# A change to a kernel

A Trainium2 kernel in Tile. Each change is traced through the code before it is run; then its result is given, and at the end why.

## The inputs

From the reference program:

~~~python
kernel_name = 'mk_prb_d2_jaxref_r4_b881b1'
~~~

The reference program's inputs, by name, type and shape:

~~~text
L0_attn_x: float32 [2, 2048, 256]
L0_attn_W_in: float32 [768, 256]
L0_attn_W_out: float32 [256, 256]
L0_attn_W_g1: float32 [128, 256]
L0_attn_W_g2: float32 [256, 128]
L0_attn_ln_w: float32 [256]
L0_ffn_weight: float32 [256, 256]
L0_ffn_bias: float32 [256]
L1_attn_Wq: float32 [256, 256]
L1_attn_bq: float32 [256]
L1_attn_Wk: float32 [256, 256]
L1_attn_bk: float32 [256]
L1_attn_Wv: float32 [256, 256]
L1_attn_bv: float32 [256]
L1_attn_Wf: float32 [256, 256]
L1_attn_bf: float32 [256]
L1_ffn_gate_W: float32 [8, 256]
L1_ffn_W_gate: float32 [8, 1024, 256]
L1_ffn_W_up: float32 [8, 1024, 256]
L1_ffn_W_down: float32 [8, 256, 1024]
~~~

## The kernel

This version passes the check below. Parts that the changes do not touch are left out, as marked.

~~~python
import math
from collections import deque
from contextlib import ExitStack
from functools import partial
from types import SimpleNamespace
import numpy as np
import concourse.bass as bass
import concourse.tile as tile
from concourse import bass_isa, mybir
from concourse._compat import with_exitstack
F32 = mybir.dt.float32
BF16 = mybir.dt.bfloat16
# ... lines 13 to 17 left out
P = 128
B, N, E = 2, 2048, 256
NT = B * N // P
TPB = N // P
ST = 512
NSTRIP = B * N // ST
HG = 2
# ... lines 25 to 29 left out
QT = 256
# ... lines 31 to 39 left out
NFULL = (2 * B * N + NE * (BS // 2 - 1)) // BS
# ... lines 41 to 67 left out
class LayerNorm:
# ... lines 69 to 74 left out
    def see(self, src, first, begin=lambda ins: ins):
# ... lines 76 to 79 left out
        for i in range(n):
            self.nc.vector.bn_aggr(self.mv[:, first + i, :], st[:, i, :])
    def apply(self, dst, src, eps=LN_EPS):
# ... lines 83 to 87 left out
        for i in range(4):
            nc.vector.tensor_scalar(
                dst[:, i, :], src[:, i, :], mv[:, i, 0:1], rstd[:, i : i + 1],
                ALU.subtract, ALU.mult,
# ... lines 92 to 113 left out
def mx_steps(nc, pool, src, v, scales, pin=lambda ins: ins, begin=lambda ins: ins):
# ... lines 115 to 133 left out
    nc.vector.scalar_tensor_tensor(nr, pw, 1.5 * 2.0**20, r, ALU.mult, ALU.subtract)
# ... lines 135 to 299 left out
class Projections:
# ... lines 301 to 330 left out
    def queries_keys(self, s, xT, pool, psum, mm):
# ... lines 332 to 334 left out
        for j in range(2):
            for g in range(2):
# ... lines 337 to 350 left out
                squares.append(square)
        return squares
    def greatest(self, s, squares, psum, mm):
        ps = psum.tile([P, ST], F32, tag="mm", name="norm_ps")
# ... lines 355 to 378 left out
def layer0(ctx, tc, a, acc, spans, c, operands, projections, besides):
# ... lines 380 to 385 left out
    ps_s = ctx.enter_context(tc.tile_pool(name="l0ps_s", bufs=2, space=PSUM))
    def mm(*args, **kwargs):
        tc.keep_in_program_order(nc.tensor.matmul(*args, **kwargs))
# ... lines 389 to 410 left out
    sums = load("sums", early(2, P), a["sums"], nc.scalar)
# ... lines 412 to 454 left out
    class Strip:
        def __init__(self, s):
# ... lines 457 to 459 left out
            self.first = s % (NSTRIP // B) == 0
            self.last = (s + 1) % (NSTRIP // B) == 0
# ... lines 462 to 499 left out
        def quantise(self, begin=lambda ins: ins):
# ... lines 501 to 503 left out
            for i in range(2):
                v = p1.tile([P, 2 * E], F32, tag="mx_v", name="mx_v", bufs=2)
                self.xd.append(v.rearrange("p (c e) -> p c e", e=E))
# ... lines 507 to 512 left out
        def queries_begin(self):
            self.q = p2.tile([P, HG, ST], F32, tag="q", name="q")
            found = []
            for h in range(HG):
# ... lines 517 to 526 left out
                found.append((ps, ls))
            self.found = []
            for h, (ps, ls) in enumerate(found):
                cs = ps_m.tile([P, 4, P], F32, tag="mm", name="c_ps")
                for n in range(4):
                    mm(
                        cs[:, n, :], lhsT=self.soft[:, n, h * P : (h + 1) * P], rhs=sums[:, 0, :],
# ... lines 534 to 539 left out
                self.found.append((ps, ls, cs))
        def queries_end(self):
            for h, (ps, ls, cs) in enumerate(self.found):
                arg = p2.tile([P, 4, P], F32, tag="arg", name="arg")
                tc.keep_in_program_order(nc.vector.tensor_tensor(arg, cs, ls, ALU.subtract))
# ... lines 545 to 552 left out
        def keys(self):
            self.kt = p2.tile([P, 4, E], F32, tag="kt", name="kt", bufs=1)
            for n2 in range(2):
                ps = ps_m.tile([P, 2, E], F32, tag="mm", name="k_ps")
                for n in range(2):
                    mm(
                        ps[:, n, :], lhsT=sums[:, 1, :], rhs=self.soft[:, 2 * n2 + n, :],
# ... lines 560 to 562 left out
                nc.vector.tensor_tensor(
                    part, ps, self.logit[:, 2 * n2 : 2 * n2 + 2, :], ALU.subtract
# ... lines 565 to 630 left out
        def keep(self, n):
            nonlocal kept
            if not (self.last and n == 3):
# ... lines 634 to 636 left out
        def chunk(self, n):
            nonlocal state, kept
            both = ps_s.tile([P, 2, HG, P], F32, tag="sm", name="o_ds_ps")
            o_ps, ds_ps = both[:, 0, :, :], both[:, 1, :, :]
            none = self.first and n == 0
            final = self.last and n == 3
# ... lines 643 to 685 left out
        def sum_up(self):
            self.norm = LayerNorm(nc, p2, expo, "2")
            for n2 in range(2):
                ps = ps_m.tile([P, 2, E], F32, tag="mm", name="y_ps")
# ... lines 690 to 740 left out
        after = strips[s + 1] if s + 1 < NSTRIP else None
        later = strips[s + 2] if s + 2 < NSTRIP else None
        before = strips[s - 1] if s else None
# ... lines 744 to 809 left out
def general_layer0(ctx, tc, a, acc, xn2T, la, c):
# ... lines 811 to 817 left out
    ps_s = ctx.enter_context(tc.tile_pool(name="l0ps_s", bufs=2, space=PSUM))
# ... lines 819 to 847 left out
        ps = ps_m.tile([P, 2, P], F32, tag="mm", name="wtr")
# ... lines 849 to 854 left out
    for s in range(NSTRIP):
# ... lines 856 to 893 left out
        ps = ps_m.tile([P, ST], F32, tag="mm", name="g1_ps")
# ... lines 895 to 991 left out
        for c2 in range(2):
            ps = ps_m.tile([P, 2, E], F32, tag="mm", name="y_ps")
# ... lines 994 to 1023 left out
class Sinkhorn:
    def __init__(self, nc, pool, psum, la, ones_mat):
        self.nc, self.pool, self.psum, self.la, self.ones_mat = nc, pool, psum, la, ones_mat
# ... lines 1027 to 1032 left out
    def take(self, t, axis):
        t = t.unsqueeze(axis).to_broadcast([P, NT, NE])
        self.nc.vector.tensor_tensor(self.la, self.la, t, ALU.subtract)
    def rows(self):
# ... lines 1037 to 1039 left out
        first = self.done == 0
        if first:
# ... lines 1042 to 1050 left out
        if first:
# ... lines 1052 to 1071 left out
def general_attention(ctx, tc, a, acc, xn2T, la, c, routing):
# ... lines 1073 to 1077 left out
    ps_o = ctx.enter_context(tc.tile_pool(name="l1ps_o", bufs=2, space=PSUM))
# ... lines 1079 to 1099 left out
    for i in range(2):
        t = w.tile([P, 4, HR], F32, tag=f"nmax{i}", name=f"nmax{i}")
        nc.vector.memset(t, 0.0)
        nmax.append(t)
# ... lines 1104 to 1142 left out
    def maxima(g, qt, qa, ka):
        forward = g < NG // 2
        for qs in range(4):
# ... lines 1146 to 1176 left out
            pending.append((qa, q0, nm))
    def attend(g, qt, qa, ka, va):
# ... lines 1179 to 1189 left out
        for n, kb in enumerate(kbs):
# ... lines 1191 to 1213 left out
            late.append((n, kb, c0, c1, pt))
# ... lines 1215 to 1226 left out
    def project_out(b, g, qt, o_sb):
        for q2 in range(2):
            ps = ps_m.tile([P, 2, E], F32, tag="mm", name="y_ps")
# ... lines 1230 to 1272 left out
def by_columns(multiply, out, left, *args, **how):
    for r in range(0, left.shape[1], HR):
        multiply(out[r : r + HR], left[:, r : r + HR], *args, **how)
class DirectSinkhorn:
    def __init__(self, nc, vector, pool, psum, la, pi, grown, ones_mat):
        self.nc, self.vector = nc, vector
        self.pool, self.psum, self.ones_mat = pool, psum, ones_mat
        self.la, self.pi, self.grown = la, pi, grown
    def steps(self):
# ... lines 1282 to 1285 left out
        vector.tensor_tensor(
            self.la, self.la, rmax.unsqueeze(2).to_broadcast(full), ALU.subtract
# ... lines 1288 to 1329 left out
def _units():
    tiles = QT // P
    def pieces_of(way, group, r, qt):
# ... lines 1333 to 1335 left out
        for j in range(1, tiles * (N // QT - 1 - qt if way else qt) + 1):
            width = min(QT, reach - 1 - P * (j - 1))
            if width > 0:
                width = -(-width // 32) * 32
                kb = qt * tiles + tiles - 1 + j if way else qt * tiles - j
                found.append((kb, QT - width if way else 0, width, None))
# ... lines 1342 to 1345 left out
    for r in range(4):
        row = deque()
        for n, ((b, way, qt), group, bank) in enumerate(parts):
            row.append((n, deque(pieces_of(way, group, r, qt))))
        rows.append(row)
    units = []
    done, begun = [[None] * len(parts) for _ in range(4)], set()
    while any(rows):
        this = len(units)
        left, masks = [deque() for _ in range(4)], []
        for r, row in enumerate(rows):
            at = slots = 0
            while row and at < WIDE:
# ... lines 1359 to 1362 left out
                first = (r, n) not in begun
# ... lines 1364 to 1386 left out
                left[r].append((r, *parts[n], kb, q0, q0 + now, at, first, not found))
                if diagonal is not None:
                    m0, m1 = max(diagonal, 0), min(diagonal + P, now)
                    if m0 < m1:
                        masks.append((r, parts[n][0][1], at + m0, m1 - m0, m0 - diagonal))
# ... lines 1392 to 1394 left out
        while any(left):
# ... lines 1396 to 1398 left out
            pieces.append(piece)
        ended = [part for n, part in enumerate(parts)
                 if all(d[n] is not None for d in done) and max(d[n] for d in done) == this]
        units.append((pieces, widths, masks, ended))
# ... lines 1403 to 1406 left out
):
# ... lines 1408 to 1410 left out
    ps_o = ctx.enter_context(tc.tile_pool(name="aps_o", bufs=1, space=PSUM))
# ... lines 1412 to 1424 left out
        ps = ps_m.tile([P, E], F32, tag="mm", name="b_ps")
# ... lines 1426 to 1435 left out
    def decide():
# ... lines 1437 to 1461 left out
        ps = ps_m.tile([1, P + 1], F32, tag="mm", name="d_ps")
# ... lines 1463 to 1469 left out
        both = p2.tile([1, P // 2], F32, tag="dboth", name="dboth")
        vector.tensor_tensor(both, row[:, 0 : P // 2], row[:, P // 2 : P], ALU.mult)
        vector.tensor_scalar(both, both, 0.98 * LIMIT**2, None, ALU.is_le)
        ok = p2.tile([1, 1], F32, tag="dok", name="dok")
        vector.tensor_reduce(ok, both, AX.X, ALU.min)
# ... lines 1475 to 1494 left out
        ps = ps_m.tile([P, 2, E], F32, tag="mm", name="f_ps")
# ... lines 1496 to 1503 left out
    def scores(pieces, widths):
        pt = p2.tile([P, 4, WIDE], F32, tag="pt", name="pt", bufs=4)
        scs = [ps_m.tile([P, WIDE], F32, tag="mm", name="sc") if width else None for width in widths]
        for r, (b, way, qt), group, bank, kb, q0, q1, at, first, last in pieces:
# ... lines 1508 to 1524 left out
    def weighted_sums(pieces, pt):
        for r, (b, way, qt), group, bank, kb, q0, q1, at, first, last in pieces:
            h, to = group * 4 + r, (1 - group) * QT
            nc.tensor.matmul(
                sums[bank][r * HR : (r + 1) * HR, to + q0 : to + q1],
                lhsT=values[b, way][:, kb, h * VC : h * VC + HR], rhs=pt[:, r, at : at + q1 - q0],
                start=first, stop=last,
            )
    units = _units()
    sums = [ps_o.tile([P, 2 * QT], F32, tag=f"o{n}", name="o_ps") for n in range(2)]
# ... lines 1535 to 1538 left out
    def add_up():
        pieces, pt, ended = waiting.popleft()
        weighted_sums(pieces, pt)
        for step, group, bank in ended:
# ... lines 1543 to 1545 left out
            vector.transpose(
                copies[step][:, group].rearrange("p j c -> p (j c)"), sums[bank][:, part]
            )
            if group:
                if len(chores) > 1:
                    do_chore()
                chores.append(normalise(*step, copies.pop(step)))
# ... lines 1553 to 1567 left out
    def rooms(name, n, shape, dt=F32):
# ... lines 1569 to 1590 left out
        rest = partial(large, "pt", 3)
        by_tile = partial(lambda t: t.rearrange("p (i r) -> p i r", r=P))
        if name == "xT":
            return by_tile(rest()[:, 3 * ST :] if n % 2 else early[:, 0:ST])
        if name == "xt":
            room = early[:, (2 + n % 2) * 2 * P : (3 + n % 2) * 2 * P]
            if n % 4 > 1:
                room = (routing.first, routing.second)[n % 2].rearrange("p t e -> p (t e)")
# ... lines 1599 to 1613 left out
        if name.endswith("_ps"):
            pool, tag = (ps_o, f"o{n % 2}") if name == "y_ps" else (ps_m, "mm")
# ... lines 1616 to 1619 left out
    ahead = experts.todo[0:2]
    for n, (pieces, widths, masks, ended) in enumerate(units):
# ... lines 1622 to 1643 left out
        before = len(chores)
        waiting.append((pieces, pt, ended))
# ... lines 1646 to 1667 left out
class Routing:
    def __init__(self, tc, vector, pool, a, c, group):
# ... lines 1670 to 1680 left out
        self.tri, self.pidx, self.bidx, self.eidx, self.before, self.rows = (
            self.constants.values()
        )
        self.weights = self.rows[:, :, 0:NE]
        self.first, self.second = (
            pool.tile([P, NT, NE], F32, tag=name, name=name) for name in ("first", "second")
# ... lines 1687 to 1694 left out
    def steps(self, pool, psum, pi):
        nc, vector = self.nc, self.vector
        first, second = self.first, self.second
# ... lines 1698 to 1720 left out
        part = tile_("sk_part", [P, NT, NE], tag="sk_part")
        for r, mark, to in ((0, first, self.weights), (1, second, part)):
# ... lines 1723 to 1728 left out
        both = tile_("both", [P, NT, NE], tag="sk_rank")
        vector.tensor_tensor(both, first, second, ALU.add)
        yield
        flat = both.rearrange("p t e -> p (t e)")
# ... lines 1733 to 1738 left out
        vector.tensor_tensor(
            place.rearrange("p t e -> p (t e)"), in_front[:, 0, :],
            upto.rearrange("p t e -> p (t e)"), ALU.subtract,
# ... lines 1742 to 1777 left out
        vector.tensor_tensor(start, end[:, 0, :], full, ALU.subtract)
        vector.tensor_scalar(start, start, float(BS), None, ALU.mult)
        away = tile_("away", [P, NE])
        vector.tensor_tensor(away, end[:, 1, :], small, ALU.subtract)
# ... lines 1782 to 1799 left out
        for to, mark in zip(self.places, (first, second)):
# ... lines 1801 to 1864 left out
    def sends(self):
        gpsimd = InOrder(self.tc, self.nc.gpsimd)
        for t in range(NT):
            for to in self.places:
# ... lines 1869 to 1873 left out
                self.c.sent.append(send.name)
# ... lines 1875 to 1880 left out
                self.tc.add_manual_dep(
# ... lines 1882 to 1885 left out
                    reason="the first waits for the table's rows to be laid",
                )
                yield
class Block:
    def __init__(self, e, n, b):
        self.e, self.n, self.b = e, n, b
        self.tiles, self.rows, self.first = NC, BS, b * BS
# ... lines 1893 to 1907 left out
    def load_places(self):
        self.at = self.e.rooms("at", self.n, [P, NC, RW])
        load = self.e.nc.sync.dma_start(
            out=self.at,
            in_=self.e.c.table[self.first : self.first + self.rows, :].rearrange(
# ... lines 1913 to 1921 left out
        nc, rooms, keep = self.e.nc, self.e.rooms, self.e.tc.keep_in_program_order
        self.to = rooms("to", self.n, [P, NC], I32)
# ... lines 1924 to 1934 left out
    def combine(self, u, part=range(4)):
# ... lines 1936 to 1938 left out
        s1, s2, s4 = (e.rooms("combo", 3 * u + n, [P, ST]) for n in range(3))
        sums = (
            (s1, up[0], up[1], ALU.add), (up[0], gate[0], up[0], ALU.subtract),
            (s2, s1, gate[0], ALU.subtract), (s4, gate[1], s2, ALU.subtract),
        )
        for n in part:
            e.vector.tensor_tensor(*sums[n])
        self.factors[u] = (gate[0], gate[1], s4, up[1], s1, s2, up[0])
    def open_rows(self):
        e, vector = self.e, self.e.vector
        ps = e.rooms("x_ps", self.n, [P, 2 * BS]).rearrange("p (i r) -> p i r", r=P)
# ... lines 1950 to 1954 left out
        vector.tensor_tensor(t, x[:, 1:3, :], x[:, 0:2, :], ALU.subtract)
        vector.tensor_tensor(s[:, 0, :], x[:, 2, :], t[:, 0, :], ALU.subtract)
        vector.tensor_tensor(s[:, 1, :], x[:, 3, :], s[:, 0, :], ALU.subtract)
        x11, x22, x21 = x[:, 0, :], x[:, 2, :], x[:, 3, :]
        self.turned = (x11, x21, x22, s[:, 1, :], t[:, 0, :], s[:, 0, :], t[:, 1, :])
    def hidden(self, others, meanwhile):
        e = self.e
        self.hT = e.rooms("hT", self.n, [P, NFC, BS])
        for u in range(2):
# ... lines 1964 to 1966 left out
            def product(n, ps, first=False, last=False):
                for f in range(4):
                    e.tensor.matmul(
                        ps[:, f, :], lhsT=self.factors[u][n - 1][:, f * P : (f + 1) * P],
                        rhs=self.turned[n - 1], start=first and f == 0, stop=last and f == 3, skip_group_check=True,
                    )
            sg = e.rooms("sg", u, [P, 2, 4, P])
            one, two = (self.hT[:, 4 * u : 4 * u + 4, c * P : (c + 1) * P] for c in range(2))
            product(1, w, first=True)
            e.scalar.copy(sg[:, 0], w)
            product(2, z, first=True, last=True)
# ... lines 1978 to 1980 left out
            product(6, w)
            e.scalar.copy(sg[:, 1], w)
            e.scalar.activation(sg[:, 0], sg[:, 0], AF.Silu)
            product(5, v, first=True)
            next(others, None)
            product(7, w)
# ... lines 1987 to 1991 left out
            product(4, w, last=True)
            e.vector.tensor_tensor(one, sg[:, 0], w, ALU.mult)
            product(3, v, last=True)
# ... lines 1995 to 1998 left out
    def add_rows(self, apart=False):
        y = self.e.rooms("y", self.n, [P, NC, E])
        if apart:
            parts = [self.e.rooms("y_ps", self.n + c, [P, ST])[:, 0:E] for c in range(NC)]
        else:
            ps = self.e.rooms("y_ps", self.n, [P, NC * E]).rearrange("p (c d) -> p c d", c=NC)
# ... lines 2005 to 2010 left out
                    )
                    if n < NFC - 2 or c < NC - 1 and not apart:
                        yield
                if apart and half:
                    self.send(c, parts[c], y, f"block {self.b}")
        if not apart:
            for c in range(NC):
                self.send(c, parts[c], y)
        yield
    def multiply(self, c, ps, chunks, begins, ends):
        for fc in chunks:
            self.e.tensor.matmul(
                ps, lhsT=self.hT[:, fc, c * P : (c + 1) * P], rhs=self.wd[:, fc, :],
                start=begins and fc == 0, stop=ends and fc == NFC - 1,
            )
    def send(self, c, ps, y, group=None):
        e = self.e
        e.nc.vector.scalar_tensor_tensor(
            y[:, c, :], ps, self.wt[:, c : c + 1], e.c.half_bias, ALU.mult, ALU.add
        )
        self.scatter(c, y, group)
    def scatter(self, c, y, group=None):
        e = self.e
        send = e.nc.gpsimd.indirect_dma_start(
            out=e.out, in_=y[:, c, :], in_offset=None,
            out_offset=bass.IndirectOffsetOnAxis(ap=self.to[:, c : c + 1], axis=0),
            compute_op=ALU.add,
        ).ins
        if group and c:
            e.tc.declare_no_dep(send, group=group, reason="no row is in two of a block's tiles")
        if group:
            e.tc.add_to_no_dep_group(group, send)
            if e.latest:
                e.tc.add_manual_dep(
                    send, e.latest,
                    mybir.DependencyInfo(mybir.DependencyClass.Sync, mybir.DependencyReason.DATA),
                    reason="the same row may be in another block",
                )
        else:
            e.latest = send.name
class Expert:
    def __init__(self, e, k):
        self.e, self.k, self.factors = e, k, {}
    def load_gate_up(self, u, parts=range(4)):
        if not u:
            self.w = self.e.rooms("wgateup", self.k, [P, 4 * FF])
            self.wgu = self.w.rearrange("p (j c f) -> p j c f", j=2, c=2)
        rows = self.e.a["wgateup"][self.k * P : (self.k + 1) * P, :]
        for n in parts:
            at = slice(n * FF + u * ST, n * FF + (u + 1) * ST)
            self.e.tc.keep_in_program_order(
                self.e.nc.sync.dma_start(out=self.w[:, at], in_=rows[:, at])
            )
    def load_down(self):
        w = self.e.rooms("wdown", self.k, [P, NFC * E])
        rows = self.e.a["wdown"][self.k * P : (self.k + 1) * P, :]
        self.e.tc.keep_in_program_order(self.e.nc.sync.dma_start(out=w, in_=rows))
        self.wd = w.rearrange("p (c d) -> p c d", c=NFC)
    combine = Block.combine
    def turn_down(self):
        vector = self.e.vector
        (b11, b12), (b21, b22) = (
            [self.wd[:, 4 * u : 4 * u + 4, h * P : (h + 1) * P] for h in range(2)] for u in range(2)
        )
        t1, t2, t3, t4 = (
            self.e.rooms("down_t", 4 * self.k + n, [P, ST]).rearrange("p (f d) -> p f d", d=P)
            for n in range(4)
        )
        vector.tensor_tensor(t1, b12, b11, ALU.subtract)
        vector.tensor_tensor(t2, b22, t1, ALU.subtract)
        vector.tensor_tensor(t3, b22, b12, ALU.subtract)
        vector.tensor_tensor(t4, b21, t2, ALU.subtract)
        self.parts = (b11, b21, b22, t4, t1, t2, t3)
class OwnBlock(Block):
    def __init__(self, e, n, b):
        super().__init__(e, n, b)
        self.expert = e.experts[n // OWN]
        self.factors = self.expert.factors
    @property
    def wd(self):
# ... lines 2091 to 2098 stand in the diff
        s1, s2, s3, s4 = (
# ... lines 2100 to 2109 stand in the diff
            yield from super().add_rows(True)
# ... lines 2111 to 2118 stand in the diff
                e.tensor.matmul(
                    to, lhsT=self.parts[n - 1][:, f, :], rhs=self.expert.parts[n - 1][:, f, :],
                    start=first and f == 0, stop=last and f == 3, skip_group_check=True,
                )
        def put(c, half, src, more):
            e.vector.scalar_tensor_tensor(
                y[:, c, half], src, self.wt[:, c : c + 1], more[:, half], ALU.mult, ALU.add
            )
        bias = e.c.half_bias
# ... lines 2128 to 2140 stand in the diff
        put(1, right, v, y[:, 1, :])
        yield
        product(4, w, last=True)
        put(1, left, w, bias)
        self.scatter(1, y)
        yield
        product(3, v, last=True)
        put(0, right, v, y[:, 0, :])
        self.scatter(0, y)
        yield
class Group:
    def __init__(self, e, g):
        self.e, self.g = e, g
        self.b = NFULL + 4 * g
        self.first = NFULL * BS + g * P
        self.tiles = [slice(r * SB, (r + 1) * SB) for r in range(4)]
    def gather(self, name, part):
        e = self.e
        rows, first = (e.c.wpart[:, part, :], NFULL) if name == "wgateup" else (e.c.wrow, 0)
        self.w = e.rooms("group_w", 0, [P, 4, 2 * FF])
        for r in range(4):
            e.nc.gpsimd.indirect_dma_start(
                out=self.w[:, r, :], out_offset=None,
                in_=e.a[name].rearrange("r (j f) -> (r j) f", f=2 * FF),
                in_offset=bass.IndirectOffsetOnAxis(
                    ap=rows[:, self.b + r - first : self.b + r - first + 1], axis=0
                ),
            )
    def load(self):
        self.at = self.e.rooms("group_at", 0, [P, RW])
        load = self.e.nc.sync.dma_start(
            out=self.at, in_=self.e.c.table[self.first : self.first + P, :]
        )
        self.e.tc.keep_in_program_order(load)
        self.e.await_rows(load)
        self.gather("wgateup", 0)
    def fetch_rows(self):
        nc, rooms, at, keep = self.e.nc, self.e.rooms, self.at, self.e.tc.keep_in_program_order
        self.to = rooms("group_to", 0, [P, 5], I32)
        keep(nc.vector.tensor_copy(self.to[:, 4:5], at[:, NE:]))
        keep(nc.vector.tensor_copy(self.to[:, 0:4], self.e.c.nowhere))
        for r, rows in enumerate(self.tiles):
            keep(nc.vector.tensor_copy(self.to[rows, r : r + 1], at[rows, NE:]))
        by = rooms("group_by", 0, [P, NE])
        keep(nc.vector.tensor_tensor(
            by, at[:, 0:NE], self.e.c.mine[:, NFULL + self.g, :], ALU.mult
        ))
        self.wt = rooms("group_wt", 0, [P, 1])
        keep(nc.vector.tensor_reduce(self.wt, by, AX.X, ALU.add))
        self.xb = rooms("group_b", 0, [P, E])
        self.e.gather_rows(self.xb, self.to[:, 4:5])
    def open_rows(self):
        nc, rooms, xb, keep = self.e.nc, self.e.rooms, self.xb, self.e.tc.keep_in_program_order
        ps = rooms("h_ps", 0, [P, 2 * BS])
        for c in range(2):
            keep(nc.tensor.transpose(
                ps[:, c * P : (c + 1) * P], xb[:, c * P : (c + 1) * P], self.e.c.ident
            ))
        self.xT = rooms("group_x", 0, [P, 2 * P])
        nc.scalar.copy(self.xT, ps[:, 0 : 2 * P])
    def products(self, part):
        for half in range(2):
            ps = self.e.rooms("h_ps", half, [P, 2 * BS])
            for c in range(2):
                for r, rows in enumerate(self.tiles):
                    at = c * FF + half * ST
                    self.e.nc.tensor.matmul(
                        ps[rows, :], lhsT=self.xT[:, c * P + r * SB : c * P + (r + 1) * SB],
                        rhs=self.w[:, r, at : at + ST], start=c == 0, stop=c == 1,
                    )
            yield slice(half * ST, (half + 1) * ST), ps
    def gate(self):
        self.h = self.e.rooms("group_s", 0, [P, FF])
        for part, ps in self.products(0):
            self.e.nc.scalar.activation(self.h[:, part], ps, AF.Silu)
        self.gather("wgateup", 1)
    def up(self):
        for part, ps in self.products(1):
            self.e.nc.vector.tensor_tensor(self.h[:, part], self.h[:, part], ps, ALU.mult)
        self.gather("wdown", 0)
    def turn(self):
        self.hT = []
        for half in range(2):
# ... lines 2224 to 2229 left out
            self.hT.append(self.e.rooms("group_h", half, [P, ST]))
# ... lines 2231 to 2233 left out
        ps = self.e.rooms("h_ps", 0, [P, 2 * BS])[:, 0:E]
# ... lines 2235 to 2253 left out
class Experts:
    block = Block
    def __init__(self, tc, a, out, c, rooms, blocks, groups):
        self.tc, self.nc, self.a, self.out, self.c = tc, tc.nc, a, out, c
        self.tensor, self.vector, self.scalar = (
            InOrder(tc, engine) for engine in (self.nc.tensor, self.nc.vector, self.nc.scalar)
        )
        self.rooms, self.latest = rooms, None
        self.experts = [Expert(self, k) for k in range(NE)]
        self.todo = [self.block(self, n, b) for n, b in enumerate(blocks)]
        self.between = deque()
        at = 3
        for g in groups:
            for behind, step in Group(self, g).steps():
                at += behind
                self.between.append((at, step))
            at += 1
    def gather_rows(self, to, at):
        self.nc.gpsimd.indirect_dma_start(
            out=to, out_offset=None, in_=self.c.normed,
            in_offset=bass.IndirectOffsetOnAxis(ap=at, axis=0),
        )
    def await_rows(self, load):
        while self.c.sent:
            self.tc.add_manual_dep(
                load.ins, self.c.sent.pop(),
                mybir.DependencyInfo(mybir.DependencyClass.Sync, mybir.DependencyReason.DATA),
                reason="the rows of the table that are loaded",
            )
    def run(self, begun=None):
        todo, between = self.todo, self.between
        if todo and begun is None:
            for block in todo[0:2]:
                block.load()
                block.load_down()
                block.fetch_rows()
            todo[0].combine(0)
            todo[0].open_rows()
        for n, block in enumerate(todo):
            if n + 2 < len(todo):
                todo[n + 2].load()
            self.bring(n)
            last = n + 1 == len(todo)
            others = todo[n - 1].add_rows() if n else begun or iter(())
            if last:
                others = self.closing(others, block)
            for part, _ in enumerate(block.hidden(others, self.meanwhile(n))):
                if part == 1 and n + 2 < len(todo):
                    todo[n + 2].fetch_rows()
                if part == 2 and not last:
                    todo[n + 1].open_rows()
            for _ in others:
                pass
            self.behind(n)
            while between and between[0][0] <= n and not last:
                between.popleft()[1]()
        for _, step in between:
            step()
    def bring(self, n):
        pass
    def meanwhile(self, n):
        todo = self.todo
        return (
            partial(todo[n].combine, 1),
            partial(todo[n + 1].combine, 0) if n + 1 < len(todo) else lambda: None,
        )
    def behind(self, n):
        if n + 2 < len(self.todo):
            self.todo[n + 2].load_down()
    def closing(self, others, block):
        while next(others, others) is None:
            next(others, None)
            yield
        yield from block.add_rows(apart=True)
class OwnExperts(Experts):
    block = OwnBlock
    def bring(self, n):
        k, part = divmod(n, OWN)
        if k + 1 < NE and part < 2:
            self.experts[k + 1].load_gate_up(part)
        elif k + 1 < NE and part == 2:
            self.experts[k + 1].load_down()
# ... lines 2336 to 2341 stand in the diff
            second.append(self.experts[0].turn_down)
        if part + 1 == OWN and k + 1 < NE:
            first.append(self.experts[k + 1].turn_down)
            second.append(partial(self.experts[k + 1].combine, 0))
# ... lines 2346 to 2352 stand in the diff
    for kind in ((blocks, ()), ((), groups)):
        with tc.tile_pool(name="moe", bufs=2) as p2, tc.tile_pool(
            name="moeps", bufs=2, space=PSUM
        ) as psum:
            def rooms(name, n, shape, dt=F32):
                pool = psum if name.endswith("_ps") else p2
                return pool.tile(shape, dt, tag=name, name=name, bufs=bufs.get(name, 2))
            Experts(tc, a, out, c, rooms, *kind).run()
def _constants():
    f32 = np.float32
    c = {"ident": np.eye(P, dtype=f32)}
    s, t = np.arange(P)[:, None], np.arange(P)[None, :]
    lvl = np.zeros((P, LEVELS + 1, P), np.int32)
    lvl[:, 0, :] = s == t
    for n in range(LEVELS):
        lvl[:, n + 1, :] = ((s >> (n + 1)) == (t >> (n + 1))) & ((s >> n) % 2 == 0) & ((t >> n) % 2 == 1)
    c["lvl"] = lvl
    mask = np.zeros((P, 2, P), f32)
    mask[:, 0, :][t > s] = NEG_INF
    mask[:, 1, :][t < s] = NEG_INF
    c["mask"] = mask
    c["keepmask"] = np.where(mask == 0, np.float32(3e38), np.float32(0))
    c["pos"] = np.stack([np.arange(N) - CENTER, np.ones(N)]).astype(f32)
    sel = np.zeros((P, P), f32)
    for h in range(4):
        sel[h * HR + HD, h * HR : (h + 1) * HR] = 1.0
    c["sel"] = sel
    to = ((s <= t) * 1 - (s <= 63)).astype(f32)
    c["sums"] = np.stack([-to, to - (s == t)], 1)
    c["sums"][:, 0, 63] = (s[:, 0] <= 63) * -1.0
    c["upto"] = (s <= t).astype(f32)
    own = np.zeros((P, HR), f32)
    own[np.arange(P), np.arange(P) // HD] = 1.0
    c["own"] = own
    c["tri"] = (s < t).astype(f32)
    c["pidx"] = np.arange(P, dtype=f32)[:, None]
    c["spare"] = np.zeros((P, E), f32)
    c["places"] = np.zeros((ROWS, RW), f32)
    c["places"][:, NE] = SPARE + np.arange(ROWS) % BS
    c["rows"] = np.zeros((P, NT, RW), f32)
    c["rows"][:, :, NE] = np.arange(NT)[None, :] * P + np.arange(P)[:, None]
    own = np.concatenate([np.arange(NFULL), np.arange(NSMALL)])
    c["bidx"] = np.broadcast_to(own[None, :, None], (P, NBLK, NE)).astype(f32)
    c["eidx"] = np.broadcast_to(np.arange(NE)[None, :], (P, NE)).astype(f32)
    c["before"] = np.tile((np.arange(NE)[None, :] < np.arange(NE)[:, None]).reshape(1, -1), (P, 1)).astype(f32)
    return c
def _slopes():
    half = H1 // 2
    base = np.float32(24.0 ** (1.0 / half))
    return (np.float32(1.0) / base ** np.arange(1, half + 1, dtype=np.float32)).astype(np.float32)
def _bias_rows():
    slopes = _slopes()
    high = (slopes.view(np.int32) & np.int32(~0xFFF)).view(np.float32)
    low = slopes - high
    pos = (np.arange(N) - CENTER).astype(np.float32)
    q, k = np.ones((2, H1, KR - HD, N), np.float32)
    q[:, 4] = -SHIFT
    for h in range(H1):
        sign = np.float32(1.0 if h < H1 // 2 else -1.0)
        for r, part in ((0, high[h % len(high)]), (2, low[h % len(low)])):
            q[h, r] = -sign * part * pos
            k[h, r + 1] = sign * part * pos
    return q, k
def _alibi_rows():
    half = H1 // 2
    slopes = _slopes()
    high = (slopes.view(np.int32) & np.int32(~0xFFF)).view(np.float32)
    low = slopes - high
    q, k = np.zeros((2, H1, HR), np.float32), np.zeros((2, H1, HR), np.float32)
    inv = np.float32(HD**0.5)
    for h in range(H1):
        sign = np.float32(1.0 if h < half else -1.0)
        for r, part in ((0, high[h % half]), (2, low[h % half])):
            q[0, h, r] = -sign * part * inv
            k[1, h, r] = 1.0
            q[1, h, r + 1] = inv
            k[0, h, r + 1] = sign * part
        k[1, h, 20] = 1.0
    return q, k
def _heads(w, at):
# ... lines 2433 to 2499 left out
~~~

## The check

Each version is built for the chip and then run in the instruction-level simulator with its race detector on. The run must end, and the outputs must be finite and agree with the reference within bounds. A version can fail by a data race, a semaphore race, a deadlock, NaN or inf, wrong values, a read of memory that it has not written, or a refusal by the build. The simulator fills memory that was never written with NaN and refuses most reads of bytes that still belong to an earlier tile. Tile gives a tile its slot at its first write; tiles of one tag take their slots in the order in which the code first writes them, while other ready work may be reordered; a deadlock over slots is found when the kernel is built.

## Change 1, to the kernel above

~~~diff
--- before.py
+++ after.py
@@ -2091,8 +2091,7 @@
         return self.expert.wd
     def load(self):
         self.load_places()
-    def sums(self):
-        vector = self.e.vector
+    def sums(self, part):
         (a11, a12), (a21, a22) = (
             [self.hT[:, 4 * u : 4 * u + 4, c * P : (c + 1) * P] for u in range(2)] for c in range(2)
         )
@@ -2100,10 +2099,11 @@
             self.e.rooms("hidden_s", n, [P, ST]).rearrange("p (f r) -> p f r", r=P)
             for n in range(4)
         )
-        vector.tensor_tensor(s1, a21, a22, ALU.add)
-        vector.tensor_tensor(s2, s1, a11, ALU.subtract)
-        vector.tensor_tensor(s3, a11, a21, ALU.subtract)
-        vector.tensor_tensor(s4, a12, s2, ALU.subtract)
+        for args in (
+            ((s1, a21, a22, ALU.add), (s2, s1, a11, ALU.subtract)),
+            ((s3, a11, a21, ALU.subtract), (s4, a12, s2, ALU.subtract)),
+        )[part]:
+            self.e.vector.tensor_tensor(*args)
         self.parts = (a11, a12, s4, a22, s1, s2, s3)
     def add_rows(self, apart=False):
         if apart:
@@ -2111,8 +2111,8 @@
             return
         e = self.e
         y = e.rooms("y", self.n, [P, NC, E])
-        ps = e.rooms("y_ps", self.n, [P, ST])
-        w, z, v = (ps[:, n * P : (n + 1) * P] for n in range(3))
+        w, both = (e.rooms("y_ps", n, [P, ST]) for n in range(2))
+        w, z, v = w[:, 0:P], both[:, 0:P], both[:, P : 2 * P]
         left, right = slice(0, P), slice(P, E)
         def product(n, to, first=False, last=False):
             for f in range(4):
@@ -2128,13 +2128,13 @@
         product(1, w, first=True)
         put(0, left, w, bias)
         yield
-        product(2, z, last=True)
+        product(2, z, first=True, last=True)
         put(0, left, z, y[:, 0, :])
         yield
         product(6, w)
         put(0, right, w, bias)
         yield
-        product(5, v)
+        product(5, v, last=True)
         yield
         product(7, w)
         put(1, right, w, bias)
@@ -2336,6 +2336,8 @@
     def meanwhile(self, n):
         k, part = divmod(n, OWN)
         first, second = [], []
+        if n:
+            first.append(partial(self.todo[n - 1].sums, 1))
         if part == 0:
             first.append(partial(self.experts[k].combine, 1))
         if n == 0:
@@ -2346,7 +2348,7 @@
         return [lambda steps=steps: [step() for step in steps] for steps in (first, second)]
     def behind(self, n):
         if n + 1 < len(self.todo):
-            self.todo[n].sums()
+            self.todo[n].sums(0)
 def layer1_experts(tc, a, out, c, blocks, groups):
     bufs = {"wgateup": 3, "wdown": 3, "xb": 3, "y": 2, "at": 5, "by": 5, "wt": 5, "to": 5,
             "h_ps": 4, "group_w": 1, "combo": 6, "xt": 4}
~~~

### Trace

1. The diff in order.
 - `sums(self, part)`: the signature gains `part`. The four `hidden_s` rooms and the `hT` slices are still formed on each call.
 - Body: part 0 writes s1, s2; part 1 writes s3, s4. `self.parts` is set on both calls.
 - `add_rows`: `y_ps` is requested twice, with n = 0 and 1. w is columns 0:128 of the first; z and v are columns 0:128 and 128:256 of the second.
 - Product 2 gains `first=True`.
 - Product 5 gains `last=True`.
 - `meanwhile(n)`: for n ≥ 1 the first list begins with `todo[n - 1].sums(1)`.
 - `behind(n)`: `sums(0)` replaces `sums()`.

2. Is the arithmetic preserved by the split? Old order was s1 = a21+a22, s2 = s1−a11, s3 = a11−a21, s4 = a12−s2. Part 0 does the first two, part 1 the last two. Only s4 reads across the cut, through s2. The operands are SBUF fp32 tiles on the Vector engine, the same as before. The values match provided that s2 on the second call names the same bytes as on the first.

3. Does the second call name the same bytes? `self.e.rooms("hidden_s", n, [P, ST])` runs again in part 1, and `self.parts` then takes the later s1 and s2. If that were a fresh `pool.tile`, s2 would be unwritten for s4 and for product 6. The branch for `hidden_s` is left out. The printed branches show a room named by `(name, n)`: `early[:, 0:ST]`, `rest()[:, 3 * ST :]` and the routing tiles are views of storage that outlives a call. The index is 0..3 for every block, as for `combo` with `3 * u + n`, whose `combine(self, u, part=range(4))` likewise asks for its rooms at each call and lets s1 be read in a later part. The printed lines favour fixed storage; the branch itself cannot be seen.

4. Which products need which sums? `product(n)` reads `self.parts[n - 1]`, with parts = (a11, a12, s4, a22, s1, s2, s3). Order 1, 2, 6, 5, 7, 4, 3 reads a11, a12, s2, s1, s3, a22, s4. So part 0 must be traced before product 6 and part 1 before product 7. `self.parts` is looked up at each product, so the replacement by part 1 is seen by the later ones.

5. First trip. At n=0, `behind(0)` traces `todo[0].sums(0)` after hidden(0) has written hT. At n=1, `others` is `todo[0].add_rows()`, and `meanwhile(1)[0]` holds `todo[0].sums(1)`. Resumption 1 emits product 1, 2 emits product 2, 3 emits product 6, 4 emits product 5, and 5 emits product 7. `hidden` shows one `next(others, None)` after `product(5, v, first=True)`; the remaining ones and the place of the `meanwhile` call are among the lines left out. Five resumptions in the u=0 half, all ahead of the call, would be needed to reach product 7 early. Middle trips repeat this for n−1.

6. Last trip. `closing` does `next(others, others)` and then `next(others, None)`, so each step advances two yields: products 1 and 2; then 6 and 5; then 7 and 4. Can product 7 come ahead of `sums(1)`? That takes a third step before the first `meanwhile` callable. The old callable there, `combine(1)`, is needed before u=1, so it lies in the u=0 half. Where in that half is not printed, and no printed line shows three steps ahead of it. Open, without a shown failure. For the last n the list still carries `todo[n - 1].sums(1)`, and the last block itself goes through `super().add_rows(True)`, which needs no sums. No block misses a part.

7. Does the delay endanger hT or s3? `sums(1)` of block n reads hT of block n during hidden(n+1), the same interval in which products 1, 2 and 4 of `add_rows` already read it. `rooms("hT", self.n, ...)` is indexed by block. `sums(0)` of block n comes after `for _ in others: pass`, so every product of block n−1 precedes it in the trace. Overwriting s1, s2 and later s3, s4 is then a write-after-read that Tile tracks.

8. PSUM rooms. `y_ps` goes to `(ps_o, f"o{n % 2}")`, and the pool has `bufs=1`. n = 0 gives o0 and n = 1 gives o1; each request is 512 fp32 = 2048 bytes, one bank, equal to the attention's `[P, 2 * QT]`. No space is added. The code earlier alternated tags; now each block takes both.

9. Can the slots deadlock? Block n−1 is first written in o0 at product 1 and in o1 at product 2. Its last readers are `put(1, left, w, bias)` and `put(0, right, v, ...)`. Block n asks for the tags in hidden(n+1), after the earlier generator has been drained. The attention's `sums` tiles are copied out by `vector.transpose` before any `add_rows`. The last block takes `self.n + c`, both tags, only after `closing` has exhausted `others`. No holder waits for a later requester.

10. Written bits. The Trainium skill states on its PSUM page that a first matmul clears the bits of the whole bank over the quadrants written, and that a matmul without it adds where the bit is set and overwrites where clear. Bank o0: product 1 with f=0 clears and writes w; f=1..3 add; products 6, 7 and 4 add. Bank o1: product 2 with f=0 has `start=first and f == 0` true, so it clears the bank and sets z's columns. Product 5 with f=0 has no start; columns 128:256 are clear, so it overwrites, and f=1..3 add. Product 3 adds to v. Without the new `first=True` stale bits would have remained; the flag is there.

11. Does `last=True` on product 5 close v too soon? The same page says the last flag has no observable effect, and `skip_group_check=True` is passed. Product 3 still adds to 5.

12. Bank conflicts: a put reads w in o0 while product 2 writes o1, which are separate banks. Product 5 in o1 against the put of z in o1 touches one bank; both are views of one tile, and Tile serialises same-bank pairs of two engines within a tensor.

13. The forecast is a pass. The riskiest access is s4's read of s2 through a second `rooms` call, together with product 7 reading s3 under `closing`; the printed rooms and the u=0 place of the callable support both, though neither is fully visible. The PSUM half is closed by `product(2, z, first=True, last=True)`. If it fails, unwritten or stale `hidden_s` data would be first.

Verdict before the run: it passes the check (chance of passing: 75 in 100).

### Result

The version passed the check.

## Why change 1 passed

A near version read memory that it had not written, or went out of bounds:

~~~text
RuntimeError: Attempt to read data for psum tensor y_ps_10229 (id: 990) accessed memory that's potentially conflicting with
  - o_ps_3649 (line 1534, id: 324)
~~~

From that version to this one:

~~~diff
--- before.py
+++ after.py
@@ -2129,5 +2129,5 @@
         put(0, left, w, bias)
         yield
-        product(2, z, last=True)
+        product(2, z, first=True, last=True)
         put(0, left, z, y[:, 0, :])
         yield
~~~

The place most easily broken is the first write into the new second bank. Before the change w, z and v shared one `y_ps` tile, so the start flag of `product(1, w, first=True)` cleared the written bits for all three. Now z and v are views of `both`, a separate tile under the other of the tags o0 and o1, which `product(1, ...)` never touches.

`product(2, z, first=True, last=True)` gives that bank its own start at f == 0. By the Trainium skill's PSUM page this clears the whole bank's bits over the quadrants written: z is overwritten, and `product(5, v, last=True)`, still without a start, finds clear bits and overwrites too.

The near version differs only in lacking `first=True`. Its message says a read for a `y_ps` tile met bytes of an `o_ps` tile, which are the attention's `sums` under the same tags. A matmul without a start accumulates where the written bits are set, and so reads what the earlier tile left there. The message does not print the bank or the instruction; product 2 on `both` is the likely pair.

The near version's effect on a chip was not run; by that page it would add to stale sums silently wherever the bits were still set.

The trace in hindsight. The forecast was right. Step 10 decided it: two banks, each needing its own start, and product 5 resting on product 2's clear. Steps 3, 5 and 6 rested on left-out lines: the `hidden_s` branch of `rooms`, the body of `large` behind `rest()`, which step 3 took for storage that outlives a call, and the place of the `meanwhile` call inside `hidden`; step 9 took it without a printed call order that the attention's `sums` are copied out before any `add_rows`. The pass settles, for the simulator's check, that s2 is readable on the second `sums` call and, for the build, that no slot cycle arises. The near run's fault lay in PSUM, in the half that step 13 said `first=True` closes; that run is of another version and does not test step 13's guess about `hidden_s`.

To carry over. When accumulators that shared one PSUM bank and one start are split over two, check that the first matmul issued into each bank, over each quadrant written, carries the start flag, and that every group without one follows a start in its own bank and quadrants and finds its columns' bits still clear.
